# A change to a kernel

A Trainium2 kernel in raw Bass. Each change is traced through the code before it is run; then its result is given, and at the end why.

## The inputs

The reference program's inputs, by name, type and shape:

~~~text
x: float32 [8, 512, 256]
itok_B_0_8: int32 [8]
condB_tauraws: float32 [8]
cond_256: float32 [8, 64]
condB_bn2: float32 [8]
cond_1024: float32 [8, 256]
L0_cond_W1: float32 [10, 256, 64]
L0_cond_b1: float32 [10, 64]
L0_cond_W2: float32 [10, 64, 256]
L0_cond_b2: float32 [10, 256]
L0_cond_gamma: float32 [10, 256]
L0_cond_beta: float32 [10, 256]
L0_ffn_Wg: float32 [8, 256]
L0_ffn_W1: float32 [8, 256, 1024]
L0_ffn_b1: float32 [8, 1024]
L0_ffn_W2: float32 [8, 1024, 256]
L0_ffn_b2: float32 [8, 256]
L1_cond_tau_ctx: float32 []
L1_cond_Wg: float32 [256, 512]
L1_cond_bg: float32 [256]
L1_cond_Wn1: float32 [64, 256]
L1_cond_bn1: float32 [64]
L1_cond_Wsoma: float32 [256, 256]
L1_cond_bsoma: float32 [256]
L1_cond_Wtemp: float32 [256, 256]
L1_cond_btemp: float32 [256]
L1_cond_Wout: float32 [256, 256]
L1_cond_gamma: float32 [256]
L1_cond_beta: float32 [256]
L1_ffn_router_w: float32 [64, 256]
L1_ffn_w_gate: float32 [64, 256, 192]
L1_ffn_w_up: float32 [64, 256, 192]
L1_ffn_w_down: float32 [64, 192, 256]
L1_ffn_ws_gate_up: float32 [256, 384]
L1_ffn_ws_down: float32 [192, 256]
~~~

## The kernel

This version passes the check below. Parts that the changes do not touch are left out, as marked.

~~~python
from contextlib import ExitStack
import concourse.bass as bass
from concourse import mybir
F32 = mybir.dt.float32
F32R = mybir.dt.float32r
BF16 = mybir.dt.bfloat16
I32 = mybir.dt.int32
U32 = mybir.dt.uint32
ALU = mybir.AluOpType
ACT = mybir.ActivationFunctionType
AX = mybir.AxisListType
P = 128
B, S, H = 8, 512, 256
TOK = B * S
CT = H // P
TT = S // P
# ... lines 17 to 23 left out
E1, TOPK, CAP, FF1 = 64, 8, 128, 192
NT = TOK // P
ZW = H + E1
# ... lines 27 to 32 left out
def level(m, per=1):
    return (m + 1 + CREDIT) * per
def wait_moved(eng, sem, m, per):
    if not isinstance(m, int) or m >= 0:
        eng.wait_ge(sem, (m + 1) * per)
def settle(eng, tally):
    eng.sem_inc(tally, 1)
def build(nc, t):
    ctx = ExitStack()
    credited = []
    def sb(name, shape, dt=F32):
        return ctx.enter_context(nc.sbuf_tensor(name, shape, dt))
    def sem(name, per=1):
        s = ctx.enter_context(nc.semaphore(name))
        if per:
            credited.append((s, per))
        return s
    out = t["out"]
    x_rows = t["x"].rearrange("b s h -> (b s) h")
    n0_rows = nc.dram_tensor("n0_rows", (TOK, H), F32, kind="Internal").ap()
    x1_rows = nc.dram_tensor("x1_rows", (TOK, H), F32, kind="Internal").ap()
    m_rows = nc.dram_tensor("m_rows", (2, D * S), F32, kind="Internal").ap()
    odd_rows = nc.dram_tensor("odd_rows", (TOK + P, H), F32, kind="Internal").ap()
    z_rows = nc.dram_tensor("z_rows", (TOK + P, ZW), F32, kind="Internal").ap()
    with ctx:
        ident = sb("ident", [P, P])
        flip = sb("flip", [P, P])
# ... lines 60 to 63 left out
        before = sb("before", [NT, NT], BF16)
        mhalf = sb("mhalf", [P, TT])
        rowbase = sb("rowbase", [P, 1], I32)
# ... lines 67 to 72 stand in the diff
        b1_0 = sb("b1_0", [P, E0, FT0])
        wg1 = sb("wg1", [P, 2 * CT, H])
        wsoma = sb("wsoma", [P, CT, H])
# ... lines 76 to 79 left out
        router = sb("router", [P, CT, E1])
# ... lines 81 to 88 left out
        gam1 = sb("gam1", [P, CT])
        bet1 = sb("bet1", [P, CT])
# ... lines 91 to 100 left out
        def sb(name, shape, dt=F32):
            return ctx_of[0].enter_context(nc.sbuf_tensor(name, shape, dt))
# ... lines 103 to 158 left out
        h1T, t8, m8 = (wide[0:rows, SLOT + n * S:SLOT + (n + 1) * S] for n, rows in enumerate((HN, D, D)))
# ... lines 160 to 164 left out
        prodT = pair(19.5)
# ... lines 166 to 168 left out
        rstd1 = sb("rstd_b", [P, TT])
        shift1 = sb("shift_b", [P, TT])
        zrow = sb("zrow", [P, TT, ZW])
        zT = sb("zT", [P, CT, S])
        top8 = sb("top8", [P, TT, 8])
        rep = sb("rep", [P, TT, E1])
        neg = sb("neg", [P, TT, E1])
# ... lines 176 to 181 stand in the diff
        hsB = sb("hsB", [P, S])
        xr = sb("xr", [P, TT, H])
        ost = sb("ost", [P, TT, H])
# ... lines 185 to 196 left out
        slots = sb("slots", [P, E1], I32)
# ... lines 198 to 201 left out
        wring = [area[:, i * WW:(i + 1) * WW] for area, order in (
            (own, range(OWN)), (head, range(HEADS)), (wide, (0, 1, *range(4, 14), 2, 3, 14, 15))) for i in order]
# ... lines 204 to 210 left out
        bank = ctx.enter_context(nc.psum_tensor("bank", [P, 8, 512], F32))
        def two(n):
            return bank[:, n:n + 2, :]
        def rows4(n):
            return bank[:, n:n + 2, :].rearrange("p k (j c) -> p (k j) c", c=H)
        decay = bank[:, 7, 0:D + 1]
# ... lines 217 to 223 stand in the diff
            return 6 if q == B - 1 else 0
        FR = FF1 - P
        LAST = slice(P - FR, P)
        assert FR == P - FR
        loaded0 = sem("loaded0", 0)
        loaded1 = sem("loaded1", 0)
        x1_set = sem("x1_set", 0)
        z_dummy = sem("z_dummy", 0)
        zeros_set = sem("zeros_set", 0)
        ident_set = sem("ident_set", 0)
        consts = sem("consts", 0)
# ... lines 235 to 240 stand in the diff
        a_stored = [sem(f"a_stored{p}", 16) for p in range(2)]
        a_xTm, a_xT, a_hm, a_h, a_ad, a_y, a_mv, a_rstd, a_nrm, a_nT, a_yT, a_lgm, a_lg = (
            sem("a_" + n) for n in ("xTm", "xT", "hm", "h", "ad", "y", "mv", "rstd", "nrm", "nT", "yT", "lgm", "lg"))
        credits = [len(credited)]
        k_sub, k_exp, k_prob, k_pT, k_sel, k_idx, k_lists, k_rev, k_tab = (
            sem("k_" + n, 0) for n in ("sub", "exp", "prob", "pT", "sel", "idx", "lists", "rev", "tab"))
        b_w1, b_w2 = sem("b_w1", 16), sem("b_w2", 32)
        b_w1h, b_w1l, b_w2h, b_w2l = sem("b_w1h"), sem("b_w1l"), sem("b_w2h"), sem("b_w2l")
        b_hi, b_lo, b_xraw = sem("b_hi"), sem("b_lo"), sem("b_xraw")
        b_got = [sem(f"b_got{p}", 0) for p in range(2)]
        b_put = [sem(f"b_put{p}", 0) for p in range(2)]
        b_take, b_place = sem("b_take"), sem("b_place")
        b_T, b_exT, b_hm, b_h, b_o, b_oa, b_out = (
            sem("b_" + n) for n in ("T", "exT", "hm", "h", "o", "oa", "out"))
        credits.append(len(credited))
        c_m8, c_t8, c_mod, c_gb, c_scan, c_add = (sem("c_" + n) for n in ("m8", "t8", "mod", "gb", "scan", "add"))
        c_no = sem("c_no", TT)
        c_mst = sem("c_mst", 16)
        c_mdl = [sem(f"c_mdl{n}", 16) for n in range(2)]
        c_pad, e_pad = sem("c_pad", 0), sem("e_pad", 0)
        c_in = [sem(f"c_in{p}", 16) for p in range(2)]
        c_xr, c_zst, c_ost = sem("c_xr", 16), sem("c_zst", 16), sem("c_ost", 16)
        (c_Tm, c_x1T, c_ctx, c_wgm, c_wgt, c_gat, c_h1m, c_h1, c_som, c_so, c_u,
         c_tem, c_gt, c_pr, c_om, c_mv, c_rs, c_zm, c_zT, c_lgm, c_neg, c_ex, c_top, c_zr,
         c_bm, c_bt, c_hsB, c_am, c_at, c_hsA, c_dm, c_fin) = (
            sem("c_" + n) for n in (
# ... lines 267 to 270 left out
        e_w = [sem(f"e_w{i}", 0) for i in range(RING // 2)]
        e_got = [sem(f"e_got{i}", 0) for i in range(ROWS)]
        e_put = [sem(f"e_put{p}", 0) for p in range(2)]
        e_sum = sem("e_sum", 0)
        (e_ms, e_R, e_Rc, e_B, e_S, e_G, e_slot, e_T, e_xT, e_gu, e_sg, e_h, e_hT, e_hc, e_d, e_ys) = (
            sem("e_" + n) for n in ("ms", "R", "Rc", "B", "S", "G", "slot", "T", "xT", "gu", "sg", "h", "hT", "hc", "d", "ys"))
# ... lines 277 to 285 left out
        def on(n):
            return 0 <= n < B
# ... lines 288 to 296 left out
        def _(sp):
            def a_load(b):
# ... lines 299 to 301 left out
                sp.dma_start(xt[p][:, :, :], x_rows[b * S:(b + 1) * S, :].rearrange("(t p) c -> p t c", p=P)).then_inc(a_x[p], 16)
# ... lines 303 to 321 left out
            def c_load(n):
                sp.wait_ge(c_Tm, level(n - 2))
                sp.dma_start(x1t[n % 2], x1_rows[n * S:(n + 1) * S, :].rearrange("(t p) c -> p t c", p=P)).then_inc(c_in[n % 2], 16)
# ... lines 325 to 330 left out
            def m_load(b, n):
# ... lines 332 to 335 left out
                sp.dma_start(md[n].rearrange("p d s -> p (d s)"), m_rows[b % 2:b % 2 + 1, n * HD * S:(n + 1) * HD * S].to_broadcast([P, HD * S])).then_inc(c_mdl[n], 16)
# ... lines 337 to 341 left out
            def row_in(q):
                sp.wait_ge(c_fin, level(q - 1))
                sp.dma_start(xr[:, :, :], x1_rows[q * S:(q + 1) * S, :].rearrange("(t p) c -> p t c", p=P)).then_inc(c_xr, 16)
            def z_store(q):
                sp.wait_ge(c_no, level(q, TT))
                sp.wait_ge(c_zr, level(q))
                sp.dma_start(z_rows[q * S:(q + 1) * S, :].rearrange("(t p) c -> p t c", p=P), zrow[:, :, :]).then_inc(c_zst, 16)
            def row_store(q):
                sp.wait_ge(c_fin, level(q))
                sp.dma_start(out[q * S:(q + 1) * S, :].rearrange("(t p) c -> p t c", p=P), ost[:, :, :]).then_inc(c_ost, 16)
            def c_step(b):
                if b > -1 and on(b + 2):
                    c_load(b + 2)
                if b == 1:
# ... lines 356 to 361 stand in the diff
                    sp.wait_ge(c_som, level(B - 1))
# ... lines 363 to 369 stand in the diff
                    sp.wait_ge(c_add, added(B - 1, D - 1))
                    for e in range(OWN + HEADS, FREED):
# ... lines 372 to 385 stand in the diff
            for e in range(RING, E1):
                e_load(e)
            sp.wait_ge(e_sum, 16)
        @block.gpsimd
        def _(pool):
            G = nc.gpsimd
            G.memset(ident[:, :], 0.0)
            pool.drain()
            G.memset(hT[AD:AD + 1, :], 1.0)
            pool.drain()
            G.affine_select(out=ident[:, :], in_=ident[:, :], compare_op=ALU.not_equal, fill=1.0, base=0,
                            pattern=[[-1, P]], channel_multiplier=1)
            pool.drain().then_inc(ident_set, 1)
            G.memset(ws_db[0:P - FR, :], 0.0)
            pool.drain()
            G.memset(tri[:, :], 1.0)
            pool.drain()
            G.memset(before[:, :], 1.0)
            pool.drain()
            G.memset(mhalf[:, :], -0.5)
            pool.drain()
            G.iota(iota_f[:, :], [[1, P]], base=0, channel_multiplier=0, allow_small_or_imprecise_dtypes=True)
            pool.drain()
            G.iota(iota_p[:, :], [[0, 1]], base=0, channel_multiplier=1, allow_small_or_imprecise_dtypes=True)
            pool.drain()
            G.iota(dummy_row[:, :], [[0, 1]], base=TOK, channel_multiplier=1, allow_small_or_imprecise_dtypes=True)
            pool.drain()
            G.iota(rowbase[:, :], [[0, 1]], base=0, channel_multiplier=S // E0)
            pool.drain()
# ... lines 415 to 420 stand in the diff
            G.affine_select(out=flip[:, :], in_=flip[:, :], compare_op=ALU.not_equal, fill=1.0, base=1 - P,
                            pattern=[[1, P]], channel_multiplier=1)
            pool.drain()
            pool.drain()
            G.affine_select(out=tri[:, :], in_=tri[:, :], compare_op=ALU.is_ge, fill=0.0, base=0,
                            pattern=[[1, P]], channel_multiplier=-1)
            pool.drain()
            G.affine_select(out=before[:, :], in_=before[:, :], compare_op=ALU.is_ge, fill=0.0, base=-1,
# ... lines 429 to 431 left out
            def a_pow(b):
# ... lines 433 to 435 left out
                G.tensor_scalar(veps[:, :], mv[p][:, :, 1], EPS, None, ALU.add)
                pool.drain()
                G.tensor_tensor(rstd[p][:, :], veps[:, :], mhalf[:, :], ALU.pow).then_inc(a_rstd, 1)
# ... lines 439 to 441 left out
            for first in (True, False):
# ... lines 443 to 445 left out
                G.tensor_tensor(lo[0][:, :], src[:, :], hi[0][:, :].bitcast(F32), ALU.subtract).then_inc(split, 1)
# ... lines 447 to 450 left out
            def b_gather(g, r):
# ... lines 452 to 454 left out
                G.tensor_copy(take[p][:, :], idxT[:, 4 * p:4 * p + 4, bass.ds(e, 1)].rearrange("p b e -> p (b e)")).then_inc(b_take, 1)
# ... lines 456 to 460 left out
            def b_put_index(g, r):
# ... lines 462 to 465 left out
                G.tensor_copy(put[p][:, :], idxT[:, 4 * p:4 * p + 4, bass.ds(e, 1)].rearrange("p b e -> p (b e)")).then_inc(b_place, 1)
                pool.wait_ge(b_place, level(s))
                settle(pool, tally)
            def b_put_rows(r, j):
                p = r & 1
                G.indirect_dma_start(x1_rows[:, :], bass.IndirectOffsetOnAxis(ap=put[p][:, j:j + 1], axis=0),
                                     ob[p][:, j, :], None, compute_op=ALU.add).then_inc(b_put[p], 16)
# ... lines 473 to 476 left out
            def rstd_of(q):
                pool.wait_ge(c_mv, level(q))
                pool.wait_ge(c_no, level(q - 1, TT))
# ... lines 480 to 484 left out
                G.tensor_tensor(shift1[:, :], shift1[:, :], rstd1[:, :], ALU.mult).then_inc(c_rs, 1)
            def drive_of(b, d):
# ... lines 487 to 491 left out
                G.tensor_tensor(drive[n % DRIVES], gb[d % 2],
                                md[d // HD][:, d % HD, :].unsqueeze(1).to_broadcast([P, CT, S]), ALU.mult).then_inc(c_u, 1)
            def add_trace(b, d):
# ... lines 495 to 498 left out
                G.tensor_tensor(acc[b % 2][:, :, :], acc[b % 2][:, :, :], trace[((D - 1) * b + d - 1) % TRACES], ALU.add).then_inc(c_add, 1)
# ... lines 500 to 510 left out
            def step(b):
# ... lines 512 to 539 left out
                if on(b):
                    drive_of(b, 6)
                if b == B:
# ... lines 543 to 549 stand in the diff
            def front_only():
                drive_of(0, 0)
                b_put_index(E0 // 2 - 1, 3)
# ... lines 553 to 558 left out
                G.memset(hsB[0:P - FR, :], 0.0).then_inc(c_pad, 1)
            conditioning(front_only, step)
            pool.wait_ge(z_dummy, 16 * 6)
            pool.wait_ge(c_zst, level(B - 1, 16))
            def e_gather(e):
# ... lines 564 to 566 left out
                G.indirect_dma_start(xg1[i][:, :], None, z_rows[:, :],
                                     bass.IndirectOffsetOnAxis(ap=slots[:, e:e + 1], axis=0)).then_inc(e_got[i], 16)
            def e_scatter(e):
                pool.wait_ge(e_ys, level(e))
                wait_moved(pool, e_put[e % 2], e // 2 - 1, 16)
                G.indirect_dma_start((out, odd_rows)[e % 2][:, :], bass.IndirectOffsetOnAxis(ap=slots[:, e:e + 1], axis=0),
                                     ys[e % 4][:, :], None, compute_op=ALU.add).then_inc(e_put[e % 2], 16)
# ... lines 574 to 584 left out
            for p in range(2):
                wait_moved(pool, e_put[p], E1 // 2 - 1, 16)
            pool.dma_start(out[0:TOK, :].rearrange("(a r) c -> a (r c)", a=P),
                           odd_rows[0:TOK, :].rearrange("(a r) c -> a (r c)", a=P),
                           accum_op=ALU.add, max_dma_last_dim=8192).then_inc(e_sum, 16)
        @block.scalar
        def _(act):
            A = nc.scalar
# ... lines 593 to 595 left out
            def a_xT_out(b):
                act.wait_ge(a_xTm, level(b))
                act.wait_ge(a_hm, level(b - 1))
                A.activation(xT[:, :, :], two(0), ACT.Copy).then_inc(a_xT, 1)
            def a_front(b):
                act.wait_ge(a_hm, level(b))
                act.wait_ge(a_ad, level(b - 1))
                A.activation(hT[0:AD, :], bank[0:AD, 2, :], ACT.Relu, bias=b1c[b % 2][:, :]).then_inc(a_h, 1)
            def a_back(b):
                act.wait_ge(a_nT, level(b))
                act.wait_ge(a_lgm, level(b - 1))
                for c in range(CT):
                    o = A.activation(yT[:, c, :], bank[:, 5 + c, :], ACT.Identity,
                                     bias=bet0[:, b, c:c + 1], scale=gam0[:, b, c:c + 1])
                o.then_inc(a_yT, 1)
            def a_store(b):
                p = b % 2
                act.wait_ge(a_nrm, level(b))
                act.dma_start(n0_rows[b * S:(b + 1) * S, :].rearrange("(t p) c -> p t c", p=P), nrm[p][:, :, :]).then_inc(a_stored[p], 16)
            a_xT_out(0)
            for b in range(B):
                a_front(b)
                if b + 1 < B:
                    a_xT_out(b + 1)
# ... lines 620 to 625 stand in the diff
            act.wait_ge(zeros_set, 1)
            act.dma_start(z_rows[TOK:TOK + P, :], zeros[:, 0:ZW]).then_inc(z_dummy, 16)
            for n in range(4):
                rows = odd_rows[n * TOK // 4:(n + 1) * TOK // 4, :]
                act.dma_start(rows.rearrange("(a r) c -> a (r c)", a=P), zeros).then_inc(z_dummy, 16)
            act.dma_start(odd_rows[TOK:TOK + P, :], zeros[:, 0:H]).then_inc(z_dummy, 16)
            act.wait_ge(k_sub, 1)
            A.activation(lg0[:, :, :, :], lg0[:, :, :, :], ACT.Exp).then_inc(k_exp, 1)
            for first in (True, False):
                src, dst, came, split = ((w1s, w1_hi, b_w1, b_w1h) if first else (w2s, w2_hi, b_w2, b_w2h))
# ... lines 636 to 641 stand in the diff
                    (wsoma[:, :, :], t["cWsomaT"].rearrange("(c p) e -> p c e", p=P)),
                    (wtemp[:, :, :], t["cWtempT"].rearrange("(c p) e -> p c e", p=P)),
# ... lines 644 to 650 stand in the diff
                    (ws_da[:, :], t["wsd"][0:P, :]),
                    (ws_db[LAST, :], t["wsd"][P:FF1, :]),
                    (bg_h[:, :], t["cbg"]),
                    (btemp_h[:, :], t["cbtemp"]),
# ... lines 655 to 662 stand in the diff
                act.dma_start(dst, src).then_inc(loaded1, 16)
                n += 1
            assert n == N_LOADED1
            WC = CT * FF0 // 4
            def w_hi(e, q, first, n):
# ... lines 668 to 672 left out
                o = A.activation(dst[q][:, n * WC:(n + 1) * WC], src[:, n * WC:(n + 1) * WC], ACT.Copy)
                o.then_inc(split, 1)
            def b_group(g, last):
                for r in range(4):
                    s, e, p, q = 4 * g + r, 2 * g + (r >> 1), r & 1, r >> 1
                    act.wait_ge(b_o, level(s - 1))
                    for f in range(FT0 + 1):
                        if f < FT0:
                            act.wait_ge(b_hm, level(8 * s + f))
                            act.wait_ge(b_lo, level(8 * s + f - 4))
                            settle(act, tally)
                            A.activation(h1_raw[f % 4][:, :], bank[:, 2 + f % 4, :], ACT.Gelu_apprx_tanh,
                                         bias=b1_0[:, bass.ds(e, 1), f]).then_inc(b_h, 1)
                        if f:
                            act.wait_ge(b_h, level(8 * s + f - 1))
                            A.activation(h1_hi[:, f - 1, :], h1_raw[(f - 1) % 4][:, :], ACT.Copy).then_inc(b_hi, 1)
                    if not (last and q == 1):
# ... lines 690 to 695 stand in the diff
            act.drain().then_inc(prep1, 1)
            def weighted(b, d):
                if b == 0 and d == 0:
# ... lines 699 to 701 left out
                for c in range(CT):
                    o = A.activation(gb[d % 2][:, c, :], gated2[b % 2][:, c, :], ACT.Copy, scale=blend[:, c, d:d + 1])
                o.then_inc(c_gb, 1)
            def x1T_out(n):
# ... lines 706 to 708 left out
                A.activation(x1T[:, :, :], two(4), ACT.Copy).then_inc(c_x1T, 1)
            def wg_out(n):
                act.wait_ge(c_wgm, level(n))
                for c in range(CT):
                    o = A.activation(bank[:, 2 + c, :], bank[:, 2 + c, :], ACT.Tanh, bias=bg_h[:, c:c + 1], scale=0.5)
                o.then_inc(c_wgt, 1)
            def h1_out(n):
                act.wait_ge(c_h1m, level(n))
                act.wait_ge(c_m8, level(n - 1))
                A.activation(h1T, bank[0:HN, h1_bank(n), :], ACT.Gelu, bias=bn1[:, :]).then_inc(c_h1, 1)
            def t8_out(n):
                act.wait_ge(c_m8, level(n))
                A.activation(t8, bank[0:D, h1_bank(n), :], ACT.Tanh, bias=bn2_h[:, :], scale=0.5).then_inc(c_t8, 1)
                act.drain()
                act.wait_ge(c_mst, level(n - 1, 16))
                A.activation(m8, t8, ACT.Copy, bias=2.0).then_inc(c_mod, 1)
# ... lines 725 to 738 left out
            def normalise(q):
                act.wait_ge(c_rs, level(q))
                act.wait_ge(c_zst, level(q - 1, 16))
                act.wait_ge(c_zm, level(q - 1))
                for j in range(TT):
                    A.activation(zrow[:, j, 0:H], rows4(0)[:, j, :], ACT.Identity, bias=shift1[:, j:j + 1],
                                 scale=rstd1[:, j:j + 1]).then_inc(c_no, 1)
            def z_out(q):
                act.wait_ge(c_zm, level(q))
                act.wait_ge(c_am, level(q - 1))
                for c in range(CT):
                    o = A.activation(zT[:, c, :], bank[:, z_bank(q) + c, :], ACT.Identity, bias=bet1[:, c:c + 1],
                                     scale=gam1[:, c:c + 1])
                o.then_inc(c_zT, 1)
            def shared_b_out(q):
                act.wait_ge(c_bm, level(q))
                act.wait_ge(c_hsB, level(q - 1))
                A.activation(sgB[:, :], bank[0:FR, 2, :], ACT.Tanh, scale=0.5).then_inc(c_bt, 1)
            def exponentials(q):
                act.wait_ge(c_neg, level(q))
                act.wait_ge(c_zr, level(q - 1))
                A.activation(ex[:, :, :], neg[:, :, :], ACT.Exp).then_inc(c_ex, 1)
            def shared_out(q):
                act.wait_ge(c_am, level(q))
                A.activation(sgA[:, :], bank[:, 2, :], ACT.Tanh, scale=0.5).then_inc(c_at, 1)
            def step(b):
# ... lines 765 to 797 left out
                if on(b - 2):
                    exponentials(b - 2)
# ... lines 800 to 809 left out
                if ahead(b + 1):
                    weighted(b + 1, 0)
# ... lines 812 to 820 stand in the diff
                h1_out(0)
                t8_out(0)
# ... lines 823 to 827 left out
            def silu(e):
                act.wait_ge(e_gu, level(e))
                act.wait_ge(e_h, level(e - 2))
                A.activation(sg1[e % 2][:, :], bank[:, 4 + e % 2, 0:FF1], ACT.Silu).then_inc(e_sg, 1)
            def hidden_out(e):
                act.wait_ge(e_hT, level(e))
                act.wait_ge(e_d, level(e - 2))
                A.activation(hidT[e % 2][:, :, :].rearrange("p k c -> p (k c)"), bank[:, 6 + e % 2, 0:2 * P],
                             ACT.Copy).then_inc(e_hc, 1)
            def rows_out(e):
                act.wait_ge(e_d, level(e))
                wait_moved(act, e_put[e % 2], e // 2 - 2, 16)
                A.activation(ys[e % 4][:, :], bank[:, 6 + e % 2, H:2 * H], ACT.Copy).then_inc(e_ys, 1)
# ... lines 841 to 848 left out
        def _(dve):
# ... lines 850 to 852 left out
            def a_front(b):
                p = b % 2
                dve.wait_ge(a_ad, level(b))
                V.tensor_tensor(y[p][:, :, :], rows4(3), xt[p][:, :, :], ALU.add).then_inc(a_y, 1)
# ... lines 857 to 958 left out
            def b_o_out(g, r):
# ... lines 960 to 962 left out
                V.tensor_tensor(ob[p][:, :, :], rows4(6), b2r[q][:, :].unsqueeze(1).to_broadcast([P, 4, H]),
                                ALU.add).then_inc(b_oa, 1)
                dve.drain()
                V.tensor_tensor(ob[p][:, :, :], ob[p][:, :, :],
                                gateT[:, 4 * p:4 * p + 4, bass.ds(e, 1)].to_broadcast([P, 4, H]),
                                ALU.mult).then_inc(b_out, 1)
# ... lines 969 to 984 left out
            dve.wait_ge(loaded1, 16 * N_LOADED1)
# ... lines 986 to 1016 left out
            def add_trace(b, d):
# ... lines 1018 to 1021 left out
                V.tensor_tensor(acc[b % 2][:, :, :], acc[b % 2][:, :, :], trace[((D - 1) * b + d - 1) % TRACES], ALU.add).then_inc(c_add, 1)
            def ctx_scan(n, held=decay):
                dve.wait_ge(c_x1T, level(n))
                dve.wait_ge(c_wgm, level(n - 1))
                for c in range(CT):
                    o = V.tensor_tensor_scan(ctxT[:, c, :], held[:, D:D + 1].to_broadcast([P, S]), x1T[:, c, :],
                                             0.0, ALU.mult, ALU.add)
                o.then_inc(c_ctx, 1)
            def gate_in(n):
                dve.wait_ge(c_wgt, level(n))
                dve.wait_ge(c_gb, level(D * (n - 2) + D - 1))
                V.scalar_tensor_tensor(gated2[n % 2], two(2), 1.0, x1T, ALU.add,
                                       ALU.mult).then_inc(c_gat, 1)
            def gate_soma(q):
                dve.wait_ge(c_gt, level(q))
                dve.wait_ge(c_so, level(q))
                dve.wait_ge(c_om, level(q - 1))
# ... lines 1039 to 1064 stand in the diff
                V.tensor_tensor(mask[:, :, :], rep[:, :, :], lgp, ALU.not_equal).then_inc(c_top, 1)
                dve.drain()
                V.tensor_copy(mask_all[:, :, q * TT:(q + 1) * TT].rearrange("p e t -> p t e"), mask[:, :, :])
# ... lines 1068 to 1074 stand in the diff
                V.scalar_tensor_tensor(hsB[LAST, :], sgB[:, :], 1.0, bank[0:FR, 2, :], ALU.add, ALU.mult)
                dve.drain()
                V.tensor_tensor(hsB[LAST, :], hsB[LAST, :], bank[LAST, 2, :], ALU.mult).then_inc(c_hsB, 1)
            def shared_a(q):
                dve.wait_ge(c_at, level(q))
                V.scalar_tensor_tensor(hsA[:, :], sgA[:, :], 1.0, bank[:, 2, :], ALU.add, ALU.mult)
                dve.drain()
                V.tensor_tensor(hsA[:, :], hsA[:, :], bank[:, 3, :], ALU.mult).then_inc(c_hsA, 1)
            def route_weights(q):
                dve.wait_ge(c_ex, level(q))
                dve.wait_ge(c_zst, level(q - 1, 16))
                V.tensor_tensor(mask[:, :, :], mask[:, :, :], ex[:, :, :], ALU.mult)
                dve.drain()
                V.tensor_reduce(wsum[:, :], mask[:, :, :], AX.X, ALU.add)
# ... lines 1089 to 1091 left out
                V.tensor_tensor(zrow[:, :, H:ZW], mask[:, :, :], wsum[:, :].unsqueeze(2).to_broadcast([P, TT, E1]),
                                ALU.mult).then_inc(c_zr, 1)
            def finish(q):
                dve.wait_ge(c_dm, level(q))
                dve.wait_ge(c_xr, level(q, 16))
                dve.wait_ge(c_ost, level(q - 1, 16))
                V.scalar_tensor_tensor(ost[:, :, :], rows4(4), 0.5, xr[:, :, :], ALU.mult, ALU.add).then_inc(c_fin, 1)
            def prep(k, part):
                if part == 0:
                    dve.wait_ge(e_R, level(k - 1))
                    V.tensor_copy(mstat[:, :, :], mask_all[:, bass.ds(4 * k, 4), :]).then_inc(e_ms, 1)
                elif part == 1:
                    dve.wait_ge(e_R, level(k))
                    dve.wait_ge(e_G, level(k - 1))
                    V.tensor_copy(Rx[:, :, 0:P], bank[0:NT, prep_bank(k), :].rearrange("p (i s) -> p i s", i=4)).then_inc(e_Rc, 1)
                elif part == 2:
                    dve.wait_ge(e_B, level(k))
                    V.tensor_copy(Bf[:, :], bank[0:NT, prep_bank(k) + 1, 508:512])
                    dve.drain()
                    V.tensor_tensor(Bn[:, :], Bf[:, :], Rx[:, :, P - 1], ALU.add)
                    V.tensor_copy(Rx[:, :, P], Bf[:, :])
                    dve.drain()
                    slot_no = iota_f[0:NT, :].unsqueeze(1).to_broadcast([NT, 4, P])
                    V.tensor_tensor(ge[:, :, :], slot_no, Bf[:, :].unsqueeze(2).to_broadcast([NT, 4, P]), ALU.is_ge)
                    V.tensor_tensor(lt[:, :, :], slot_no, Bn[:, :].unsqueeze(2).to_broadcast([NT, 4, P]), ALU.is_lt)
                    dve.drain()
                    V.tensor_tensor(sel[:, :, :], ge[:, :, :], lt[:, :, :], ALU.mult).then_inc(e_S, 1)
                else:
                    grp = rows4(prep_bank(k))
                    dve.wait_ge(e_G, level(k))
                    V.tensor_copy(meta[:, :, :], grp[:, :, P:P + 3])
                    dve.drain()
                    V.tensor_scalar(cb[:, :], meta[:, :, 0], -1.0, iota_p[:, :], ALU.mult, ALU.add)
                    dve.drain()
                    V.tensor_tensor(cmp[:, :, 0:P - 1], grp[:, :, 0:P - 1], cb[:, :].unsqueeze(2).to_broadcast([P, 4, P - 1]), ALU.is_le)
                    dve.drain()
                    V.tensor_reduce(pos[:, :], cmp[:, :, 0:P - 1], AX.X, ALU.add)
                    dve.drain()
                    V.scalar_tensor_tensor(slot_f[:, :], pos[:, :], dummy_row[:, :], meta[:, :, 1], ALU.subtract, ALU.add)
                    dve.drain()
                    V.tensor_tensor(slot_g[:, :], slot_f[:, :], meta[:, :, 2], ALU.mult)
                    dve.drain()
                    V.tensor_scalar(slots[:, bass.ds(4 * k, 4)], slot_g[:, :], dummy_row[:, :], None, ALU.add).then_inc(e_slot, 1)
            def drain_share():
# ... lines 1136 to 1138 left out
                shared_b(B - 2)
                route_weights(B - 2)
                gate_soma(B - 1)
                shared_a(B - 2)
                stats(B - 1)
# ... lines 1144 to 1155 stand in the diff
                dve.drain()
            def step(b):
                if b == B:
# ... lines 1159 to 1168 left out
                if on(b - 2):
                    shared_b(b - 2)
# ... lines 1171 to 1218 left out
            def hidden(e):
                dve.wait_ge(e_sg, level(e))
                dve.wait_ge(e_hT, level(e - 2))
                V.scalar_tensor_tensor(hrow[e % 2][:, :], bank[:, 4 + e % 2, FF1:2 * FF1], share[e % 4][:, :],
                                       sg1[e % 2][:, :], ALU.mult, ALU.mult).then_inc(e_h, 1)
# ... lines 1224 to 1243 left out
        def _(pe):
            T = nc.tensor
# ... lines 1246 to 1279 left out
            def a_logits(b):
                pe.wait_ge(a_yT, level(b))
                pe.wait_ge(a_lg, level(b - 1))
                for j in range(TT):
                    for c in range(CT):
                        o = T.matmul(bank[:, 7, j * E0:(j + 1) * E0], yT[:, c, j * P:(j + 1) * P], wg0[:, c, :],
# ... lines 1286 to 1299 left out
            a_logits(B - 1)
            pe.wait_ge(consts, 1)
            pe.wait_ge(k_prob, 1)
# ... lines 1303 to 1308 stand in the diff
            pe.wait_ge(k_lists, 1)
            T.matmul(bank[:, 2, 0:B * E0], flip[:, :], lists[:, 0, 1, :], start=True, stop=True)
            T.matmul(bank[:, 2, B * E0:2 * B * E0], flip[:, :], lists[:, 1, 1, :], start=True, stop=True).then_inc(k_rev, 1)
            pe.wait_ge(k_tab, 1)
            def b_T_in(s, p, m):
                wait_moved(pe, b_got[p], m, 64)
                pe.wait_ge(b_xraw, level(s - 1))
                for j in range(4):
                    for c in range(CT):
                        o = T.transpose(bank[:, c, j * P:(j + 1) * P], xg0[p][:, j, c * P:(c + 1) * P], ident[:, :])
                o.then_inc(b_T, 1)
            def b_group(g, last):
                for r in range(4):
# ... lines 1322 to 1325 left out
                    for f in range(FT0):
                        pe.wait_ge(b_h, level(8 * s + f - 4))
                        for c in range(CT):
                            at = slice(c * FF0 + f * P, c * FF0 + (f + 1) * P)
                            for n, (w, x) in enumerate(((w1_hi, ex_hi), (w1_hi, ex_lo), (w1_lo, ex_hi))):
                                o = T.matmul(bank[:, 2 + f % 4, :], w[q][:, at], x[p][:, c, :],
# ... lines 1332 to 1357 left out
            def x1T_in(n):
                pe.wait_ge(c_in[n % 2], level(n // 2, 16))
                pe.wait_ge(c_fin, level(n - 4))
# ... lines 1361 to 1373 left out
            def temp_in(q):
# ... lines 1375 to 1377 left out
                pe.wait_ge(c_fin, level(q - 2))
                project(4, wtemp, [acc[q % 2][:, 0, :], acc[q % 2][:, 1, :]]).then_inc(c_tem, 1)
            def t8_in(n):
                pe.wait_ge(c_h1, level(n))
                T.matmul(bank[0:D, h1_bank(n), :], wn2[:, :], h1T, start=True, stop=True).then_inc(c_m8, 1)
            def wg_in(n):
                pe.wait_ge(c_ctx, level(n))
                pe.wait_ge(c_hsA, level(n - 3))
# ... lines 1386 to 1389 left out
            def out_in(q):
                pe.wait_ge(c_pr, level(q))
                pe.wait_ge(c_top, level(q - 1))
                for j in range(TT):
# ... lines 1394 to 1400 stand in the diff
                    for c in range(CT):
                        o = T.transpose(bank[:, z_bank(q) + c, j * P:(j + 1) * P], zrow[:, j, c * P:(c + 1) * P], ident[:, :])
                o.then_inc(c_zm, 1)
            def logits_in(q):
                pe.wait_ge(c_zT, level(q))
                for j in range(TT):
                    for c in range(CT):
                        o = T.matmul(bank[:, 0, j * E1:(j + 1) * E1], zT[:, c, j * P:(j + 1) * P], router[:, c, :],
                                     start=(c == 0), stop=(c == CT - 1))
                o.then_inc(c_lgm, 1)
            def shared_b_in(q):
# ... lines 1412 to 1414 left out
                pe.wait_ge(c_hsA, level(q - 1))
                for c in range(CT):
                    o = T.matmul(bank[:, 2, :], ws_gu[:, c, P:2 * P], zT[:, c, :], start=(c == 0),
                                 stop=(c == CT - 1))
                o.then_inc(c_bm, 1)
            def shared_a_in(q, half=None):
                if half != 1:
                    pe.wait_ge(c_hsB, level(q))
                for n, lo in ((0, 0), (1, 2 * P)):
                    if half in (None, n):
                        for c in range(CT):
                            o = T.matmul(bank[:, 2 + n, :], ws_gu[:, c, lo:lo + P], zT[:, c, :], start=(c == 0),
                                         stop=(c == CT - 1))
                if half != 0:
                    o.then_inc(c_am, 1)
            def down_in(q):
                pe.wait_ge(c_hsA, level(q))
# ... lines 1432 to 1435 left out
                pe.wait_ge(c_fin, level(q - 1))
# ... lines 1437 to 1440 left out
            def prep(k, part):
                if part == 0:
                    pe.wait_ge(e_ms, level(k))
                    pe.wait_ge(e_slot, level(k - 1))
                    for i in range(4):
                        o = T.matmul(bank[0:NT, prep_bank(k), i * P:(i + 1) * P], mstat[:, i, :], tri[:, :], start=True, stop=True)
                    o.then_inc(e_R, 1)
                elif part == 1:
                    pe.wait_ge(e_Rc, level(k))
                    settle(pe, tally)
                    T.matmul(bank[0:NT, prep_bank(k) + 1, 508:512], before[:, :], Rx[:, :, P - 1], start=True, stop=True).then_inc(e_B, 1)
                else:
                    pe.wait_ge(e_S, level(k))
                    for i in range(4):
                        o = T.matmul(rows4(prep_bank(k))[:, i, 0:P + 3], sel[:, i, :], Rx[:, i, :], start=True, stop=True)
                    o.then_inc(e_G, 1)
            def drain_share():
                logits_in(B - 2)
                shared_b_in(B - 2)
# ... lines 1460 to 1475 stand in the diff
            def step(b):
                if b == B:
# ... lines 1478 to 1486 left out
                if on(b - 2):
                    logits_in(b - 2)
# ... lines 1489 to 1522 left out
            pe.wait_ge(c_fin, level(B - 1))
# ... lines 1524 to 1537 left out
            def hidden_in(e):
# ... lines 1539 to 1541 left out
                T.transpose(bank[:, 6 + e % 2, P:2 * P], hrow[e % 2][:, FR:FF1], ident[:, :]).then_inc(e_hT, 1)
            def down(e):
# ... lines 1544 to 1547 left out
                for n in range(2):
                    at = CT * 2 * FF1 + n * H
                    m = T.matmul(o, hidT[e % 2][:, n, :], w[:, at:at + H], start=(n == 0), stop=(n == 1))
# ... lines 1551 to 1553 left out
            for e in range(E1 + 2):
                if e < E1:
                    gate_up(e)
                if 0 < e <= E1:
                    hidden_in(e - 1)
                if e + 2 < E1:
# ... lines 1560 to 1562 left out
                if e == 0:
                    prep(1, 2)
                if 0 < e < 4:
                    prep(2, e - 1)
# ... lines 1567 to 1573 stand in the diff
    ("aW1", "L0_cond_W1", ""), ("ab1", "L0_cond_b1", ""), ("aW2", "L0_cond_W2", ""),
    ("ab2", "L0_cond_b2", ""), ("agam", "L0_cond_gamma", "columns"), ("abet", "L0_cond_beta", "columns"),
    ("fWgT", "L0_ffn_Wg", "transposed"), ("fW1", "L0_ffn_W1", ""), ("fb1", "L0_ffn_b1", "partition first"),
# ... lines 1577 to 1583 stand in the diff
]
def kernel(**inputs):
    import numpy as np
# ... lines 1587 to 1590 left out
    gate, up = (np.asarray(inputs[name]).reshape(E1, CT, P, FF1).swapaxes(1, 2) for name in ("L1_ffn_w_gate", "L1_ffn_w_up"))
    wdown = np.asarray(inputs["L1_ffn_w_down"])
    both = np.concatenate([gate, up], axis=-1).reshape(E1, P, CT * 2 * FF1)
    packed = {"mwp": np.concatenate([both, wdown[:, :P]], axis=-1), "mwd": wdown[:, P:]}
    for short, name, layout in LAYOUT:
        a = packed[short] if layout == "packed" else np.asarray(inputs[name])
        if layout == "transposed":
            a = a.T
        elif layout == "columns":
# ... lines 1600 to 1611 left out
~~~

## The check

Each version is built for the chip and then run in the instruction-level simulator with its race detector on. The run must end, and the outputs must be finite and agree with the reference within bounds. A version can fail by a data race, a semaphore race, a deadlock, NaN or inf, wrong values, a read of memory that it has not written, or a refusal by the build. The simulator fills memory that was never written with NaN and refuses most reads of bytes that still belong to an earlier tile.

## Change 1, to the kernel above

~~~diff
--- before.py
+++ after.py
@@ -67,6 +67,11 @@
         rowbase_f = sb("rowbase_f", [P, 1])
         own = sb("own", [P, OWN * WW])
         zeros = own[:, 0:TOK // 4 * H // P]
+        early = own[:, TOK // 4 * H // P:]
+        wraw = early[:, 0:CT * H].rearrange("p (c k) -> p c k", c=CT)
+        rg, rb, rc, rw_own = (early[:, CT * H + n * CT * E1:CT * H + (n + 1) * CT * E1].rearrange("p (c e) -> p c e", c=CT) for n in range(4))
+        less, centre = (early[:, CT * H + 4 * CT * E1 + n * P:CT * H + 4 * CT * E1 + (n + 1) * P] for n in range(2))
+        bshift = sb("bshift", [P, E1])
         wg0 = sb("wg0", [P, CT, E0])
         gam0 = sb("gam0", [P, B, CT])
         bet0 = sb("bet0", [P, B, CT])
@@ -176,6 +181,8 @@
         mask = sb("mask", [P, TT, E1])
         ex = sb("ex", [P, TT, E1])
         wsum = sb("wsum", [P, TT])
+        score = sb("score", [P, TT, E1])
+        rw = flip[:, :].rearrange("p (c e) -> p c e", c=CT)
         sgA = sb("sgA", [P, S])
         sgB = sb("sgB", [FF1 - P, S])
         hsA = sb("hsA", [P, S])
@@ -217,7 +224,7 @@
         def h1_bank(n):
             return 6 if n else 4
         def prep_bank(k):
-            return 6 if k == 0 else 1
+            return 0 if k == 0 else 1
         def prep_start(k):
             return 4 * k - 8 - (0 if k < 4 else 1 if k == 4 else 2)
         def z_bank(q):
@@ -235,6 +242,7 @@
         tally = sem("tally", 0)
         prep1 = sem("prep1", 0)
         prep1a = sem("prep1a", 0)
+        l_in, l_act, l_pe = (sem("l_" + n, 0) for n in ("in", "act", "pe"))
         N_CONST0 = 2
         a_x = [sem(f"a_x{p}", 16) for p in range(2)]
         a_in = [sem(f"a_in{p}", 16 * 6) for p in range(2)]
@@ -356,6 +364,7 @@
                     wait_moved(sp, b_put[1], E0 - 1, 64)
                 if b == 3:
                     sp.wait_ge(z_dummy, 16 * 6)
+                    sp.wait_ge(l_act, 4)
                     for e in range(OWN):
                         e_load(e)
                 if b == B - 1:
@@ -363,7 +372,7 @@
                     sp.wait_ge(c_gat, level(B - 1))
                     for e in range(OWN, OWN + HEADS):
                         e_load(e)
-                if on(b - 2):
+                if on(b - 2) and b - 2 != B - 1:
                     row_in(b - 2)
                 if b == B:
                     z_store(B - 2)
@@ -372,14 +381,14 @@
                         e_load(e)
                 if ahead(b + 1):
                     m_load(b + 1, 0)
-                if on(b - 2) and b != B:
+                if on(b - 2) and b < B:
                     z_store(b - 2)
                 if ahead(b + 1):
                     m_load(b + 1, 1)
                 if on(b - 2):
                     row_store(b - 2)
                 if b == B:
-                    sp.wait_ge(c_om, level(B - 1))
+                    sp.wait_ge(l_pe, 4)
                     for e in range(FREED, RING):
                         e_load(e)
             conditioning(c_first, c_step)
@@ -415,6 +424,10 @@
             G.memset(Rx[:, :, P + 2], 1.0)
             pool.drain()
             G.iota(Rx[:, :, P + 1], [[0, 4]], base=0, channel_multiplier=P, allow_small_or_imprecise_dtypes=True)
+            pool.drain()
+            G.memset(less, -1.0 / H)
+            pool.drain()
+            G.tensor_tensor(centre, ident[:, :], less, ALU.add)
             pool.drain()
             G.memset(flip[:, :], 0.0)
             pool.drain()
@@ -543,7 +556,7 @@
                     pool.wait_ge(c_add, added(B - 1, D - 1))
                     for r in range(FREED):
                         G.memset(wdb[r][0:P - FR, :], 0.0)
-                    pool.wait_ge(c_om, level(B - 1))
+                    pool.wait_ge(l_pe, 4)
                     for r in range(FREED, RING):
                         o = G.memset(wdb[r][0:P - FR, :], 0.0)
                     o.then_inc(e_pad, 1)
@@ -620,6 +633,11 @@
                 if b:
                     a_back(b - 1)
                     a_store(b - 1)
+                if b == 2:
+                    act.dma_start(wraw, t["cWout"].rearrange("(c p) k -> p c k", p=P)).then_inc(l_in, 16)
+                    act.dma_start(gam1[:, :], t["cgam"]).then_inc(l_in, 16)
+                    act.dma_start(bet1[:, :], t["cbet"]).then_inc(l_in, 16)
+                    act.dma_start(router[:, :, :], t["routerT"].rearrange("(c p) e -> p c e", p=P)).then_inc(l_in, 16)
             a_back(B - 1)
             a_store(B - 1)
             act.dma_start(x1_rows.rearrange("(a r) c -> a (r c)", a=P), x_rows.rearrange("(a r) c -> a (r c)", a=P)).then_inc(x1_set, 16)
@@ -636,6 +654,16 @@
                 act.wait_ge(came, level(0, 16 if first else 32))
                 for n in range(4):
                     A.activation(dst[0][:, n * 512:(n + 1) * 512], src[:, n * 512:(n + 1) * 512], ACT.Copy).then_inc(split, 1)
+            act.wait_ge(l_in, 16 * 4)
+            for c in range(CT):
+                A.activation(rg[:, c, :], router[:, c, :], ACT.Copy, scale=gam1[:, c:c + 1])
+                o = A.activation(rb[:, c, :], router[:, c, :], ACT.Copy, scale=bet1[:, c:c + 1])
+            o.then_inc(l_act, 1)
+            act.wait_ge(l_pe, 1)
+            A.activation(bshift[:, :], bank[:, 3, CT * E1:(CT + 1) * E1], ACT.Copy, scale=-float(H))
+            A.activation(rc, bank[:, 3, 0:CT * E1].rearrange("p (c e) -> p c e", c=CT), ACT.Copy).then_inc(l_act, 1)
+            act.wait_ge(l_pe, 2)
+            A.activation(rw_own, bank[:, 4, 0:CT * E1].rearrange("p (c e) -> p c e", c=CT), ACT.Copy).then_inc(l_act, 1)
             n = 0
             for dst, src in (
                     (wg1[:, :, :], t["cWgT"].rearrange("(c p) e -> p c e", p=P)),
@@ -644,7 +672,6 @@
                     (wout[:, :, :], t["cWoutT"].rearrange("(c p) e -> p c e", p=P)),
                     (wn1[:, :, :], t["cWn1T"].rearrange("(c p) e -> p c e", p=P)),
                     (wn2[:, :], t["cWn2T"]),
-                    (router[:, :, :], t["routerT"].rearrange("(c p) e -> p c e", p=P)),
                     (ws_gu[:, :, 0:FF1], t["wsgu"][:, 0:FF1].rearrange("(c p) e -> p c e", p=P)),
                     (ws_gu[:, :, FF1:2 * P], t["wsgu"][:, FF1 + P:].rearrange("(c p) e -> p c e", p=P)),
                     (ws_gu[:, :, 2 * P:], t["wsgu"][:, FF1:FF1 + P].rearrange("(c p) e -> p c e", p=P)),
@@ -655,8 +682,6 @@
                     (bsoma[:, :], t["cbsoma"]),
                     (bn1[:, :], t["cbn1"].rearrange("(a o) -> a o", o=1)),
                     (bn2_h[:, :], t["cbn2"].rearrange("(d o) -> d o", o=1)),
-                    (gam1[:, :], t["cgam"]),
-                    (bet1[:, :], t["cbet"]),
                     (tau[:, 0:D], t["tau"].rearrange("(o d) -> o d", o=1).to_broadcast([P, D])),
                     (tau[:, D:D + 1], t["tau_ctx"].rearrange("(o d) -> o d", o=1).to_broadcast([P, 1])),
                     (blend[:, :, :], t["blendT"].rearrange("(c p) d -> p c d", p=P))):
@@ -690,6 +715,8 @@
                         for n in range(4):
                             w_hi(e + 1, 1 - q, p == 0, n)
             ffn(act, b_group)
+            act.wait_ge(l_act, 3)
+            A.activation(rw, rw_own, ACT.Copy).then_inc(l_act, 1)
             act.wait_ge(prep1a, 1)
             A.activation(alpha[:, :], tau[:, :], ACT.Exp)
             A.activation(blend[:, :, :], blend[:, :, :], ACT.Exp)
@@ -812,9 +839,14 @@
                 if ahead(b + 1):
                     weighted(b + 1, 1)
             def last_step():
+                act.wait_ge(c_fin, level(B - 2))
+                act.dma_start(xr[:, :, :], x1_rows[(B - 1) * S:B * S, :].rearrange("(t p) c -> p t c", p=P)).then_inc(c_xr, 16)
                 z_out(B - 1)
+                exponentials(B - 1)
                 shared_b_out(B - 1)
-                exponentials(B - 1)
+                act.wait_ge(c_zr, level(B - 1))
+                act.wait_ge(c_no, level(B - 1, TT))
+                act.dma_start(z_rows[(B - 1) * S:B * S, :].rearrange("(t p) c -> p t c", p=P), zrow[:, :, :]).then_inc(c_zst, 16)
                 shared_out(B - 1)
             def front_only():
                 x1T_out(0)
@@ -1039,26 +1071,41 @@
                 V.scalar_tensor_tensor(prodT[:, :, :], two(4), 1.0, soma[q % 2][:, :, :], ALU.add,
                                        ALU.mult).then_inc(c_pr, 1)
             def stats(q):
-                dve.wait_ge(c_om, level(q))
+                if q == B - 1:
+                    dve.wait_ge(l_pe, 3)
+                else:
+                    dve.wait_ge(c_om, level(q))
                 dve.wait_ge(c_rs, level(q - 1))
                 for j in range(TT):
+                    if q == B - 1 and j == TT // 2:
+                        dve.wait_ge(c_om, level(q))
                     V.bn_stats(stat1[:, j, :], rows4(0)[:, j, :])
                 dve.drain()
                 for j in range(TT):
                     V.bn_aggr(mv1[:, j, :], stat1[:, j, :])
                 dve.drain().then_inc(c_mv, 1)
             lgp = bank[:, 0, 0:TT * E1].rearrange("p (t e) -> p t e", e=E1)
-            def to_exponents():
+            def scores_of(q):
+                if q < B - 1:
+                    dve.wait_ge(c_lgm, level(q))
+                    settle(dve, tally)
+                    return lgp
+                dve.wait_ge(l_pe, 4)
+                dve.wait_ge(c_rs, level(q))
+                for j in range(TT):
+                    V.scalar_tensor_tensor(score[:, j, :], bank[:, 3, j * E1:(j + 1) * E1], rstd1[:, j:j + 1], bshift[:, :], ALU.mult, ALU.add)
+                dve.drain()
+                return score[:, :, :]
+            def to_exponents(lgp):
                 V.tensor_tensor(neg[:, :, :], lgp, top8[:, :, 0:1].to_broadcast([P, TT, E1]), ALU.subtract).then_inc(c_neg, 1)
             def pick(q):
-                dve.wait_ge(c_lgm, level(q))
-                settle(dve, tally)
+                lgp = scores_of(q)
                 for j in range(TT):
                     V.max(top8[:, j, :], lgp[:, j, :])
                 dve.drain()
                 dve.wait_ge(c_ex, level(q - 1))
                 if q < B - 1:
-                    to_exponents()
+                    to_exponents(lgp)
                 for j in range(TT):
                     V.match_replace(rep[:, j, :], top8[:, j, :], lgp[:, j, :], -3.0e38)
                 dve.drain()
@@ -1068,7 +1115,7 @@
                 if q == B - 1:
                     dve.drain()
                     prep(0, 0)
-                    to_exponents()
+                    to_exponents(lgp)
             def shared_b(q):
                 dve.wait_ge(c_bt, level(q))
                 dve.wait_ge(c_dm, level(q - 1))
@@ -1144,12 +1191,12 @@
                 finish(B - 2)
             def last_share():
                 pick(B - 1)
-                shared_b(B - 1)
                 prep(0, 1)
                 route_weights(B - 1)
                 prep(0, 2)
+                shared_b(B - 1)
+                prep(0, 3)
                 shared_a(B - 1)
-                prep(0, 3)
                 prep(1, 0)
                 finish(B - 1)
                 prep(1, 1)
@@ -1303,6 +1350,18 @@
             for j in range(TT // 2):
                 o = T.transpose(bank[:, 0, j * P:(j + 1) * P], prob[:, j, :, :].rearrange("p h n -> p (h n)"), ident[:, :])
             o.then_inc(k_pT, 1)
+            pe.wait_ge(l_act, 1)
+            for c in range(CT):
+                T.matmul(bank[:, 3, c * E1:(c + 1) * E1], centre, rg[:, c, :], start=True, stop=False)
+                T.matmul(bank[:, 3, c * E1:(c + 1) * E1], less, rg[:, 1 - c, :], start=False, stop=True)
+            for c in range(CT):
+                o = T.matmul(bank[:, 3, CT * E1:(CT + 1) * E1], less, rb[:, c, :], start=(c == 0), stop=(c == CT - 1))
+            o.then_inc(l_pe, 1)
+            pe.wait_ge(l_act, 2)
+            for k in range(CT):
+                for c in range(CT):
+                    o = T.matmul(bank[:, 4, k * E1:(k + 1) * E1], wraw[:, c, k * P:(k + 1) * P], rc[:, c, :], start=(c == 0), stop=(c == CT - 1))
+            o.then_inc(l_pe, 1)
             pe.wait_ge(k_sel, 1)
             T.transpose(bank[:, 1, 0:P], gval[:, :], ident[:, :])
             T.transpose(bank[:, 1, P:2 * P], gidx_f[:, :], ident[:, :]).then_inc(k_idx, 1)
@@ -1394,7 +1453,17 @@
                     for c in range(CT):
                         o = T.matmul(rows4(0)[:, j, :], prodT[:, c, j * P:(j + 1) * P], wout[:, c, :],
                                      start=(c == 0), stop=(c == CT - 1))
+                    if q == B - 1 and j == TT // 2 - 1:
+                        o.then_inc(l_pe, 1)
                 o.then_inc(c_om, 1)
+            def raw_scores():
+                pe.wait_ge(c_hsA, level(B - 2))
+                pe.wait_ge(l_act, 4)
+                for j in range(TT):
+                    for c in range(CT):
+                        o = T.matmul(bank[:, 3, j * E1:(j + 1) * E1], prodT[:, c, j * P:(j + 1) * P], rw[:, c, :],
+                                     start=(c == 0), stop=(c == CT - 1))
+                o.then_inc(l_pe, 1)
             def z_in(q):
                 for j in range(TT):
                     pe.wait_ge(c_no, level(q - 1, TT) + (j + 1 if z_bank(q) else TT))
@@ -1460,16 +1529,15 @@
                 temp_in(B - 1)
                 shared_a_in(B - 2)
                 out_in(B - 1)
+                raw_scores()
                 down_in(B - 2)
                 z_in(B - 1)
             def last_share():
-                logits_in(B - 1)
+                prep(0, 0)
+                prep(0, 1)
                 shared_b_in(B - 1)
-                prep(0, 0)
-                shared_a_in(B - 1, 0)
-                prep(0, 1)
-                shared_a_in(B - 1, 1)
                 prep(0, 2)
+                shared_a_in(B - 1)
                 down_in(B - 1)
                 prep(1, 0)
                 prep(1, 1)
@@ -1567,7 +1635,7 @@
                 for k in range(3, E1 // 4):
                     if 0 <= e - prep_start(k) < 3:
                         prep(k, e - prep_start(k))
-N_LOADED1 = 22
+N_LOADED1 = 19
 LAYOUT = [
     ("x", "x", ""), ("ids", "itok_B_0_8", ""), ("tau", "condB_tauraws", ""),
     ("cWn2T", "cond_256", "transposed"), ("cbn2", "condB_bn2", ""), ("blendT", "cond_1024", "transposed"),
@@ -1577,7 +1645,7 @@
     ("fW2", "L0_ffn_W2", ""), ("fb2", "L0_ffn_b2", ""), ("tau_ctx", "L1_cond_tau_ctx", ""),
     ("cWgT", "L1_cond_Wg", "transposed"), ("cbg", "L1_cond_bg", "columns"), ("cWn1T", "L1_cond_Wn1", "transposed"),
     ("cbn1", "L1_cond_bn1", ""), ("cWsomaT", "L1_cond_Wsoma", "transposed"), ("cbsoma", "L1_cond_bsoma", "columns"),
-    ("cWtempT", "L1_cond_Wtemp", "transposed"), ("cbtemp", "L1_cond_btemp", "columns"), ("cWoutT", "L1_cond_Wout", "transposed"),
+    ("cWtempT", "L1_cond_Wtemp", "transposed"), ("cbtemp", "L1_cond_btemp", "columns"), ("cWoutT", "L1_cond_Wout", "transposed"), ("cWout", "L1_cond_Wout", ""),
     ("cgam", "L1_cond_gamma", "columns"), ("cbet", "L1_cond_beta", "columns"), ("routerT", "L1_ffn_router_w", "transposed"),
     ("mwp", "L1_ffn_w_*", "packed"), ("mwd", "L1_ffn_w_down", "packed"),
     ("wsgu", "L1_ffn_ws_gate_up", ""), ("wsd", "L1_ffn_ws_down", ""),
~~~

### Trace

1. The diff in order.
   - Views `early`, `wraw`, `rg`, `rb`, `rc`, `rw_own`, `less`, `centre` in `own` past `zeros`; new `bshift`, `score`; `rw` is a view of `flip`.
   - `prep_bank(0)` goes from 6 to 0; new semaphores `l_in`, `l_act`, `l_pe`.
   - SP: waits `l_act` 4 before filling `own`; `row_in(B-1)` and `z_store(B-1)` leave; `c_om` becomes `l_pe` 4, also in Pool.
   - Pool: writes `less`, `centre`.
   - ACT: four early DMAs, a weight fold through banks 3 and 4, `rw` written after `ffn`, reordered `last_step` with two DMAs.
   - DVE: split `stats`, `scores_of`, reordered `last_share`.
   - PE: fold matmuls in banks 3 and 4, `raw_scores` in bank 3, `logits_in(B-1)` gone, reordered `last_share`.
   - `N_LOADED1` 22 to 19; `cWout` added.

2. Sizes. WW = CT*2*FF1 + H = 768 + 256 = 1024. `zeros` takes 1024*256/128 = 2048 columns. `early` needs 512 + 4*128 + 2*128 = 1280, ending at 3328, so OWN must be at least 4; its value is left out. `rw` has 2*64 = 128 columns, exactly `flip`. New space is 256 B + 1 KiB per partition. Three loads are removed, and 22 - 3 = 19.

3. Is the algebra right? `centre` = I - 1/H, `less` = -1/H. Block c of bank 3 is centre·rg_c + less·rg_(1-c), the mean removal over 256 rows. Columns 128:192 hold -(1/H)·sum(rb), and `scale=-float(H)` restores the sum. `wraw[:, c, k block]` has Wout rows on partitions, so bank 4 gives Wout^T·rc. With `rstd1` and `bshift` this is the logit of the normalised row. Whether `wout` is rescaled after loading stands on lines left out. Each `start=True` in bank 3 clears bits, not data, as the Trainium skill's PSUM page states; each column group is finished before the next starts, so the sums survive.

4. Fold inputs. Pool drains between `ident`, `less` and `centre`; PE waits `consts` before the fold, though the increment is on a left-out line. The four DMAs bring `l_in` to 64 and ACT waits for 64, the full count. `router` reaches PE through `l_act` 1, and `gam1`, `bet1` are used by ACT after the same wait. Closed on these lines.

5. Does the fold deadlock? ACT gives `l_act` 1, PE gives `l_pe` 1, ACT gives `l_act` 2, PE gives `l_pe` 2, ACT gives `l_act` 3. ACT's earlier wait `came` is on weight loads and does not need PE's later work as printed. No cycle.

6. Bank 3 reuse. ACT reads `bank[:, 3, 0:128]` and 128:192 before `l_act` 2. PE executes `pe.wait_ge(l_act, 2)` before going on. Its later bank-3 write at f = 1 in `b_group` is therefore ordered after both reads.

7. Bank 4 reuse. Question: what holds PE's next bank-4 write behind ACT's read? The read is `A.activation(rw_own, bank[:, 4, 0:CT * E1]...)` giving `l_act` 3. After `l_pe` 2, PE waits `k_sel`, `k_lists`, `k_tab`, does `b_T_in`, and in `b_group` writes `bank[:, 2 + f % 4, :]`; at s = 0, f = 2 that is bank 4.
   - Its printed wait is `b_h` at `level(8 * s + f - 4)` = level(-2), met by the initial credit, with no ACT `b_h` increment required.
   - `k_exp` is before the fold on ACT. The first `w1_hi` and `w2_hi` splits (`b_w1h`, `b_w2h`) are also before `act.wait_ge(l_in, 16 * 4)`, so waiting on them says nothing about `rw_own`.
   - ACT's whole `b_group` is printed and makes no `ex_hi` or `ex_lo`, so `b_exT` does not come from ACT.
   - PE next waits on `l_act` in `raw_scores`, at 4, far later.
   
   The four lines left out at 1322 to 1325 could hold another wait, but no printed ACT increment between `rw_own` and the first bank-4 write is available to PE except `l_act` itself, and every ACT `b_h` comes after `rw_own` while the first four trips ask for none. The write and read share bank 4 and all quadrants. The PSUM page calls a TensorE write beside a ScalarE read in one bank and quadrant a collision that hardware does not arbitrate. In time the read probably happens first; in order it is unguarded.

8. `own` refill: `l_act` 4 follows `l_pe` 2 and the read of `rw_own`; `z_dummy` covers `zeros`. `rw` over `flip`: PE's flip matmuls precede `b_hm`, which ACT waits for all through `ffn`. Both close.

9. `stats(B-1)`: `l_pe` 3 comes after rows j = 0, 1, which fill bank 0; DVE reads bank 0 while PE writes bank 1, and waits `c_om` before j = 2. Closed.

10. `raw_scores`: `c_hsA` level(B-2) frees bank 3 from `shared_a(B-2)`; PE's next bank-3 write, `shared_a_in(B-1)`, waits `c_hsB(B-1)`, which DVE issues after `pick(B-1)` read the scores. The SP and Pool waits on `l_pe` 4 cover both `out_in` and `raw_scores` as readers of `prodT`. `score` has one PSUM input; `rstd1` is covered by `c_rs(B-1)`.

11. `prep_bank(0)` = 0: banks 0 and 1 were last read by `normalise(B-1)`, and `z_in(B-1)` waits all its `c_no` before PE reaches `prep(0, 0)`. `prep(1, 0)` on bank 1 waits `e_slot` 0, after DVE's last read of banks 0 and 1.

12. Tail order. ACT `exponentials` needs `c_neg`, given after DVE `prep(0, 0)`; PE `shared_b_in` follows `prep(0, 1)`, which needs only `e_Rc`; DVE `route_weights` needs `c_ex`; `shared_b` needs `c_bt`. No cycle. The removed `logits_in(B-1)` carried the visible `c_zT` wait; whether `shared_b_in` has its own is on left-out lines 1412 to 1414.

13. Moved DMAs. ACT's `xr` load waits `c_fin(B-2)`, which itself followed `c_xr(B-2)`, so the two queues' increments on `c_xr` cannot mix. ACT's `z_rows` store waits `c_zr(B-1)`, which followed `c_zst(B-2)`. Both close.

14. Weighing. The arithmetic, tail order and shared semaphores hold on the printed lines. The one fault they show is step 7: ACT's read of bank 4 and PE's first `b_group` write there have no ordering wait, and it comes early, ahead of the uncertain `c_zT` of step 12, which would also be a race. The forecast is a data race reported on PSUM bank 4, with doubt left by unseen waits.

Verdict before the run: it fails with a data race (chance of passing: 36 in 100).

### Result

The version failed with a data race.

~~~text
PsumBankConflict: PSUM bank conflict (core 0): PE WRITE(bank) and the earlier Activation READ(bank) both use PSUM bank 4, partitions 0-31, and nothing orders them: the earlier instruction is Activation instruction #69 and engine PE is only synchronized with Activation instructions through #68.
Prior Instruction I-2560 : ACT Activation wait:S[l_pe]>=2 out=[dt.float32@own_set+2944:[[6400, 128], [1, 128]]] in=[dt.float32@bank_set+2048:[[4096, 128], [1, 128]], 0, 1, 0] func=ActivationFunctionType.Copy  update:S[l_act]++1
Current Instruction I-7890 :  PE Matmult wait:S[b_h]>=11 out=[dt.float32@bank_set+2048:[[4096, 128], [1, 512]]] in=[dt.float32r@ex_hi0_set:[[1024, 128], [1, 512]], dt.float32r@w1_hi0_set+256:[[2048, 128], [1, 128]]] start_tensor_calc=True stop_tensor_calc=False tile_size=(128, 128) tile_position=(0, 0) 
~~~

## Trying a fix

Step 7 found this: Activation #69 is the `rw_own` copy, while PE knows only #68, the `rc` copy. `b_h` at least 11 is `level(-2)`, initial credit alone. PE needs `l_act` 3 before `b_group`. Step 12's removed `c_zT` wait likewise deserves restoring.

~~~diff
--- before.py
+++ after.py
@@ -1370,4 +1370,5 @@
             T.matmul(bank[:, 2, B * E0:2 * B * E0], flip[:, :], lists[:, 1, 1, :], start=True, stop=True).then_inc(k_rev, 1)
             pe.wait_ge(k_tab, 1)
+            pe.wait_ge(l_act, 3)
             def b_T_in(s, p, m):
                 wait_moved(pe, b_got[p], m, 64)
@@ -1536,4 +1537,5 @@
                 prep(0, 0)
                 prep(0, 1)
+                pe.wait_ge(c_zT, level(B - 1))
                 shared_b_in(B - 1)
                 prep(0, 2)
~~~

The third `l_act` increment completes with the bank 4 read, so every `b_group` write follows it. ACT needs only `l_pe` 2 for it, and its fourth increment comes after the third, so neither deadlock nor semaphore race follows. `c_zT` at B - 1 needs `z_in(B - 1)`, already issued by PE. No space is added. A later fault in the reordered tail or in left-out lines, hidden until now by this early stop, remains the main risk. Chance of passing: 77 in 100.

The patched version passed the check.

The run confirms that `pe.wait_ge(l_act, 3)` cures the race; the patched version was not run on a chip. It gives up a possible overlap of `rw_own` with the gathers' transposes and the bank 2 and 3 matmuls, since a wait just before the first bank 4 write would do. The `c_zT` hunk guesses at lines 1412 to 1414, so its need is not proven.

## Why change 1 failed

The deciding rule is in the Trainium skill's PSUM page: two engines on one bank and quadrant need an order. A wait supplies it only if it needs an increment given after the earlier access. Before the change the printed lines have no ACT read of bank 4 between `k_prob` and `b_group`, so the initial credit of `b_h` truthfully said that the bank was free. The fold borrowed the bank without renewing that claim.

By that page a chip would be exposed too: an overlap raises `PSUM_COLLISION` and can corrupt the read, and a PE write landing first would spoil `rw`. How often they would overlap was not run.

The trace in hindsight. The trace's forecast was right. Step 7 decided it; the message confirms that lines 1322 to 1325, left out, hold no saving wait.

Step 2 is false at "WW = 1024" and "OWN must be at least 4". `down` reads `at = CT * 2 * FF1 + n * H` for n in 0 and 1, so WW is 768 + 512 = 1280. The message's row of 6400 gives OWN = 5, and 3328 columns need only 3 slots.

Step 12's doubt about `c_zT` rested on left-out lines. The patched version adds that wait itself, so its pass does not show whether `shared_b_in` already had one. Step 4's `consts` increment and step 3's `wout` scaling are settled for the check.

To carry over. When a fold borrows PSUM banks ahead of a credited pipeline, check that every evacuating read, the last included, is ordered, by a direct wait or a chain of waits, before another engine's next write to its bank and quadrant; a wait met by an initial credit given before that read does not order it on the first trips.
